# A change to a kernel

A Trainium2 kernel in raw Bass. Each change is traced through the code before it is run; then its result is given, and at the end why.

## The inputs

From the reference program:

~~~python
kernel_name = 'mk_flamingo_gated_d1_seqx_r4_2a0895'
~~~

The reference program's inputs, by name, type and shape:

~~~text
x: float32 [4, 512, 256]
ctx_1024: float32 [4, 64, 256]
g_xattn: float32 [1]
g_ffn: float32 [1]
L0_xattn_Wq: float32 [256, 1024]
L0_xattn_Wk: float32 [256, 1024]
L0_xattn_Wv: float32 [256, 1024]
L0_xattn_Wo: float32 [1024, 256]
L0_xattn_bo: float32 [256]
L0_ffn_W1: float32 [8, 256, 1024]
L0_ffn_b1: float32 [8, 1024]
L0_ffn_W2: float32 [8, 1024, 256]
L0_ffn_b2: float32 [8, 256]
L0_ffn_gate_W: float32 [256, 8]
L0_ffn_shared_W: float32 [256, 256]
L0_ffn_shared_b: float32 [256]
L0_ffn_gamma: float32 [256]
L0_ffn_beta: float32 [256]
~~~

## The kernel

This version passes the check below. Parts that the changes do not touch are left out, as marked.

~~~python
from contextlib import ExitStack
import numpy as np
import concourse.bass as bass
from concourse import mybir
P = 128
B, S, D = 4, 512, 256
NCTX = 64
HEADS, DH = 16, 64
INNER = HEADS * DH
EXPERTS, HID = 8, 1024
CHOICES = 2
TOKENS = B * S
TILES = TOKENS // P
TPB = S // P
DC = D // P
HC = HID // P
# ... lines 17 to 20 left out
BANK = 512
QUARTERS = 4
QW = DC * HID * 2 // QUARTERS
EARLY = 2
SPLIT_LEAD = 2
W_SCALE = 256.0
H_SCALE = 16.0
ACC_SCALE = 2.0
# ... lines 29 to 36 left out
AX = mybir.AxisListType.X
def build(nc, x, ctx_in, g_xattn, g_ffn, Wq, Wk, Wv, Wo, bo, W1, b1, W2, b2, gate_W, shared_W, shared_b,
          gamma, beta, out, xn2_dram, acc_dram):
    stack = ExitStack()
    with stack:
        def sb(name, shape, dt=f32):
            return stack.enter_context(nc.sbuf_tensor(name, shape, dt))
        def sem(name):
            return stack.enter_context(nc.semaphore(name))
        WE = sb("WE", [P, EXPERTS, QUARTERS * QW])
        W16 = WE[:, :, :].rearrange("p e n -> p (e n)").bitcast(f16).rearrange(
# ... lines 48 to 56 left out
        stage = sb("stage", [P, 2, QW])
        X = sb("X", [P, TILES, D])
        XR = sb("XR", [P, TILES * D])
        VBD = XR[:, :].rearrange("p (j b h k) -> p j b h k", j=JC, b=B, h=2)
        XN2T = XR[:, :].rearrange("p (t n) -> p t n", t=TILES)
        b2_bc = XR[:, 0:EXPERTS * D].rearrange("p (e n) -> p e n", e=EXPERTS)
        AT = sb("AT", [P, 4 * HID])
# ... lines 64 to 69 left out
        sm = AT[:, 3920:4080].rearrange("p (a t) -> p a t", t=TILES)
# ... lines 71 to 77 left out
        BUF = sb("BUF", [P, 2048])
# ... lines 79 to 82 left out
        xn_b = [BUF[:, 1024 + 256 * s:1280 + 256 * s] for s in range(2)]
        xnT_b = [BUF[:, 1536 + 256 * s:1792 + 256 * s].rearrange("p (c n) -> p c n", c=DC) for s in range(2)]
        eq_hi = BUF[:, 0:PAIRS * MTILES // 2].bitcast(f16).rearrange("p (n m) -> p n m", m=MTILES)
        cmp = BUF[0:1, 640:640 + MTILES * EXPERTS].rearrange("p (m e) -> p m e", e=EXPERTS)
        RT = [BUF[:, 1024 + 128 * n:1152 + 128 * n].rearrange("p (t e) -> p t e", e=EXPERTS) for n in range(5)]
# ... lines 88 to 94 left out
        sW = R2[:, 0:512].rearrange("p (c n) -> p c n", c=DC)
        sb_row = R2[0:1, 512:768]
# ... lines 97 to 101 left out
        res = R2[:, 1220:1732].rearrange("p (s n) -> p s n", s=2)
        b1_rows = R2[0:EXPERTS * HC, 1732:1732 + P]
        ident = sb("ident", [P, P])
        upper = sb("upper", [P, P], bf16)
        ones_b = sb("ones_b", [P, P], bf16)
        ones_row = sb("ones_row", [1, P])
        gW = sb("gW", [P, DC, EXPERTS])
        bo_bc = sb("bo_bc", [P, D])
        tgam = sb("tgam", [P, D])
        tbet = sb("tbet", [P, D])
        tg = sb("tg", [P, 2])
        b1T = sb("b1T", [P, EXPERTS * HC])
        st = sb("st", [P, TILES, 6])
        mv = sb("mv", [P, TILES, 2])
        rstd = sb("rstd", [P, TILES])
        nmr = sb("nmr", [P, TILES])
        st2 = sb("st2", [P, 2, 6])
        mv2 = sb("mv2", [P, 2, 2])
        ve2 = sb("ve2", [P, 2])
        rs2 = sb("rs2", [P, 2, 2])
        mhalf = sb("mhalf", [P, TILES])
# ... lines 123 to 129 stand in the diff
        iota_m = sb("iota_m", [P, MTILES])
        rank8 = sb("rank8", [P, EXPERTS])
        pad_row = sb("pad_row", [P, 1])
        etf = sb("etf", [1, MTILES])
        etile = sb("etile", [1, MTILES], i32)
        w16 = sb("w16", [P, 2, CHOICES, TILES], f16)
# ... lines 136 to 139 left out
        PS = stack.enter_context(nc.psum_tensor("PS", [P, 8, BANK], f32))
        S_ps = [PS[:, 0, :], PS[:, 1, :]]
        PT_ps = [PS[:, 2, :], PS[:, 3, :]]
        O_ps = PS[:, 4, 0:D]
        xT_ps, x2T_ps = PS[:, 5, 0:D], PS[:, 6, D:2 * D]
        G_ps = PS[:, 6, 0:TILES * EXPERTS]
        rank_ps = PS[:, 7, 0:TILES * EXPERTS]
        cnt_ps = PS[:, 6, 256:256 + EXPERTS]
        tab_ps = PS[:, 7, 256:256 + 3 * MTILES]
# ... lines 149 to 154 stand in the diff
        b1_mm, b1_ready = sem("b1_mm"), sem("b1_ready")
        tanh_ready, bo_ready, gb_ready = sem("tanh_ready"), sem("bo_ready"), sem("gb_ready")
        ln1_mv, ln1_ready = sem("ln1_mv"), sem("ln1_ready")
        s_mm, xT_mm, x2T_mm, pT_mm, o_mm, g_mm = [sem(n) for n in "s_mm xT_mm x2T_mm pT_mm o_mm g_mm".split()]
        xn_ready, xT_ready, exp_ready, pT_ready, xn2_ready, x2T_ready = [
            sem(n) for n in "xn_ready xT_ready exp_ready pT_ready xn2_ready x2T_ready".split()]
        mx_ready, shifted, sum_ready, rinv_ready, x2_ready, st2_ready, mv2_ready = [
            sem(n) for n in "mx_ready shifted sum_ready rinv_ready x2_ready st2_ready mv2_ready".split()]
        p_ready, bo_added, ve2_ready, pow2_ready, rstd2_ready = [
            sem(n) for n in "p_ready bo_added ve2_ready pow2_ready rstd2_ready".split()]
        st_xn2 = [sem(f"st_xn2_{s}") for s in range(2)]
        st_x2T = [sem(f"st_x2T_{s}") for s in range(2)]
        dchain, pchain = sem("dchain"), sem("pchain")
# ... lines 168 to 175 stand in the diff
        h_ready, y1_ready = sem("h_ready"), sem("y1_ready")
        xsTh_ready, gelu_done, gh_ready = sem("xsTh_ready"), sem("gelu_done"), sem("gh_ready")
        xsTl_ready, gl_ready, yb_ready, y_ready, gi_ready = [
            sem(n) for n in "xsTl_ready gl_ready yb_ready y_ready gi_ready".split()]
        last_scaled, last_lo, eq_ready, pool_oh, etile_ready = [
            sem(n) for n in "last_scaled last_lo eq_ready pool_oh etile_ready".split()]
        ld_f = [sem(f"ld_f{k}") for k in range(B)]
        f_last, f_cen, f_norm, f_gam, f_rstd, f_ve, f_pow, f_out, st_out = [
            sem(n) for n in "f_last f_cen f_norm f_gam f_rstd f_ve f_pow f_out st_out".split()]
        dve_waits, pool_waits = sem("dve_waits"), sem("pool_waits")
        block = stack.enter_context(nc.Block())
        def wait(eng, s, value):
            if not isinstance(value, int) or value > 0:
                eng.wait_ge(s, value)
# ... lines 190 to 192 left out
        def at(ap, i):
            if isinstance(i, int):
                return ap[:, i]
            one = ap[:, bass.ds(i, 1)]
            return one.rearrange("p o n -> p (o n)") if len(one.shape) == 3 else one
# ... lines 198 to 203 left out
        def col(ap, i):
            return ap[:, i:i + 1] if isinstance(i, int) else ap[:, bass.ds(i, 1)]
# ... lines 206 to 209 left out
        def quarter_of(e, v):
            if v < DC:
                w = W1[:, P * v:P * (v + 1), :]
            else:
                w = W2[:, QW // D * P * (v - DC):QW // D * P * (v - DC + 1), :]
            one = w[e] if isinstance(e, int) else w[bass.ds(e, 1)].rearrange("o r n -> (o r) n")
            return one if v < DC else one.rearrange("(j p) n -> p j n", p=P)
        def stage_of(s, v):
            return stage[:, s, :] if v < DC else stage[:, s, :].rearrange("p (j n) -> p j n", n=D)
        def split_high(act, q, s):
            wait(act, ldq[s], 16 * (q // 2 + 1) if isinstance(q, int) else 16 * q[0])
            k = q if isinstance(q, int) else q[1]
            dst = W16[:, :, 0, :]
            act.activation(at(dst, k), stage[:, s, :], ACT.Copy, scale=W_SCALE).then_inc(hi_done, 1)
        def split_low(dve, q, s):
            k = q if isinstance(q, int) else q[1]
            wait(dve, hi_done, k + 1)
            dve.scalar_tensor_tensor(at(W16[:, :, 1, :], k), stage[:, s, :], W_SCALE, at(W16[:, :, 0, :], k),
                                     ALU.mult, ALU.subtract).then_inc(lo_done, 1)
        def step_quarters(i, g, u):
            if isinstance(i, int):
                first = QUARTERS * EARLY
                own = [first + 2 * i, first + 2 * i + 1] if i < 2 else []
                return own + ([first + QUARTERS + i - SPLIT_LEAD] if i >= SPLIT_LEAD else [])
            k = i + QUARTERS * (EARLY + 1) - SPLIT_LEAD
            return [(g + (QUARTERS * (EARLY + 1) - SPLIT_LEAD) // 2 + 1, k)]
        KT0, QT0, A0 = 1, 1 + JC // 2, 1 + JC
# ... lines 237 to 242 stand in the diff
            wait(eng, pre_act, (n + 1) // 2)
        A_PEEL_END = 14
        def attention_steps(eng, step):
            for i in range(4):
# ... lines 247 to 262 left out
        def _(sp):
            def load(q):
                e, v = divmod(q, QUARTERS)
                wait(sp, lo_done, q - 1)
                sp.dma_start(stage_of(q % 2, v), quarter_of(e, v)).then_inc(ldq[q % 2], 16)
# ... lines 268 to 271 left out
            for b in range(B):
                sp.dma_start(X[:, TPB * b:TPB * (b + 1), :], x_t[:, TPB * b:TPB * (b + 1), :]).then_inc(ld_x, 16)
            sp.dma_start(Wv_sb, Wv.rearrange("(c p) n -> p c n", p=P)).then_inc(ld_wv, 16)
            sp.dma_start(Wo_sb, Wo.rearrange("(j p) n -> p j n", p=P)).then_inc(ld_wo, 16)
            first = QUARTERS * (EARLY + 1)
            for q in range(first):
                load(q)
            with sp.Fori(0, B) as b:
                for v in range(QUARTERS):
                    wait(sp, lo_done, 4 * b + (first + v - 1))
                    sp.dma_start(stage_of(v % 2, v), quarter_of(b + (EARLY + 1), v)).then_inc(ldq[v % 2], 16)
                    i = b * TPB + v
                    wait(sp, xn2_ready, i + 1)
                    sp.dma_start(at(xn2_rows, i), xn2_b[v % 2]).then_inc(st_xn2[v % 2], 16)
# ... lines 286 to 293 stand in the diff
                if t in (1, 3):
# ... lines 295 to 301 stand in the diff
            for s in range(2):
                sp.wait_ge(sc[s], 16 * ((MTILES - s + 1) // 2))
            for k in range(B):
                sp.dma_start(F[:, TPB * k:TPB * (k + 1), :], acc_rows[:, TPB * k:TPB * (k + 1), :]
                             ).then_inc(ld_f[k], 16)
            for k in range(B):
                sp.wait_ge(f_out, k + 1)
                wait(sp, f_last, sum(LAST_BY_DVE[:k + 1]))
                sp.dma_start(out_t[:, TPB * k:TPB * (k + 1), :], X[:, TPB * k:TPB * (k + 1), :]
# ... lines 311 to 314 left out
        def _(pool):
            pool.memset(ident[:, :], 0.0).then_inc(c_pool, 1)
            pool.memset(upper[:, :], 1.0).then_inc(c_pool, 1)
            pool.memset(ones_b[:, :], 1.0).then_inc(c_pool, 1)
            pool.memset(ones_row[:, :], 1.0).then_inc(c_pool, 1)
            pool.memset(res[:, 0, :], 0.0).then_inc(c_pool, 1)
            pool.memset(mhalf[:, :], -0.5).then_inc(c_half, 1)
            pool.wait_ge(c_pool, 5)
            pool.affine_select(out=ident[:, :], in_=ident[:, :], compare_op=ALU.not_equal, fill=1.0, base=0,
                               pattern=[[-1, P]], channel_multiplier=1).then_inc(c_ident, 1)
            pool.affine_select(out=upper[:, :], in_=upper[:, :], compare_op=ALU.is_gt, fill=0.0, base=0,
                               pattern=[[1, P]], channel_multiplier=-1).then_inc(c_pool, 1)
            pool.memset(XR[:, :], 0.0).then_inc(c_vbd, 1)
            pool.dma_start(acc_dram[TOKENS:TOKENS + P, :], res[:, 0, :]).then_inc(pad_acc, 16)
            pool.iota(tokid[:, :], pattern=[[P, TILES]], base=1, channel_multiplier=1,
                      allow_small_or_imprecise_dtypes=True).then_inc(c_pool, 1)
            pool.iota(iota_m[:, :], pattern=[[1, MTILES]], base=0, channel_multiplier=0,
                      allow_small_or_imprecise_dtypes=True).then_inc(c_pool, 1)
            pool.iota(rank8[:, :], pattern=[[-1, EXPERTS]], base=EXPERTS, channel_multiplier=0,
                      allow_small_or_imprecise_dtypes=True).then_inc(c_pool, 1)
            pool.iota(pad_row[:, :], pattern=[[0, 1]], base=TOKENS + 1, channel_multiplier=1,
                      allow_small_or_imprecise_dtypes=True).then_inc(c_pool, 1)
            pool.wait_ge(tanh_ready, 1)
            pool.wait_ge(ld_small, 16 * 6)
            pool.tensor_scalar(bo_bc[:, :], bo_bc[:, :], tg[:, 0:1], None, ALU.mult).then_inc(bo_ready, 1)
            pool.tensor_scalar(tgam[:, :], tgam[:, :], tg[:, 1:2], None, ALU.mult).then_inc(gb_ready, 1)
            pool.tensor_scalar(tbet[:, :], tbet[:, :], tg[:, 1:2], None, ALU.mult).then_inc(gb_ready, 1)
            pool.wait_ge(ln1_mv, 1)
            pool.wait_ge(c_half, 1)
            pool.tensor_tensor(rstd[:, :], nmr[:, :], mhalf[:, :], ALU.pow).then_inc(pchain, 1)
            pool.wait_ge(pchain, 1)
            pool.tensor_tensor(nmr[:, :], mv[:, :, 0], rstd[:, :], ALU.mult).then_inc(pchain, 1)
            pool.wait_ge(pchain, 2)
            pool.tensor_scalar(nmr[:, :], nmr[:, :], -1.0, None, ALU.mult).then_inc(ln1_ready, 1)
            pool.wait_ge(bo_ready, 1)
            def step(g, u):
                i = 2 * g + u
                static = isinstance(i, int)
                if not static or i < TILES:
                    wait(pool, xn_ready, i + 1)
                    pool.tensor_tensor(at(X, i), at(X, i), bo_bc[:, :], ALU.add).then_inc(bo_added, 1)
                    for h in range(2):
# ... lines 357 to 359 left out
                        pool.tensor_tensor(w, w, r, ALU.mult).then_inc(p_ready, 1)
# ... lines 361 to 375 left out
            pool.wait_ge(s_mm, 2 * TILES)
            pool.iota(iota_lo[:, :], pattern=[[1, P]], base=0, channel_multiplier=0,
                      allow_small_or_imprecise_dtypes=True).then_inc(c_pool, 1)
            pool.memset(cum[:, :, :], 0.0).then_inc(c_pool, 1)
            def last_low(v):
                q = QUARTERS * (EXPERTS - 1) + v
                pool.wait_ge(last_scaled, v + 1)
                pool.wait_ge(hi_done, q + 1)
# ... lines 384 to 413 left out
            def mix(g, u):
# ... lines 415 to 418 left out
                if not static or i >= 1:
# ... lines 420 to 423 left out
                    pool.indirect_dma_start(acc_dram, bass.IndirectOffsetOnAxis(ap=scol[s], axis=0), ys[:, s, :],
                                            None, compute_op=ALU.add).then_inc(sc[s], 16)
# ... lines 426 to 430 left out
            def add_residual(k):
                part = slice(TPB * k, TPB * (k + 1) - LAST_BY_DVE[k])
                pool.wait_ge(f_gam, k + 1)
                pool.tensor_tensor(X[:, part, :], X[:, part, :], F[:, part, :], ALU.add).then_inc(f_out, 1)
            for k in range(B):
                tiles = slice(TPB * k, TPB * (k + 1))
                pool.wait_ge(f_ve, k + 1)
                pool.tensor_tensor(rstd[:, tiles], nmr[:, tiles], mhalf[:, 0:TPB], ALU.pow).then_inc(f_pow, 1)
# ... lines 439 to 442 left out
        def _(act):
            act.dma_start(tg[:, 0:1], g_xattn.partition_broadcast(P)).then_inc(ld_small, 16)
            act.dma_start(tg[:, 1:2], g_ffn.partition_broadcast(P)).then_inc(ld_small, 16)
            act.dma_start(gW[:, :, :], gate_W.rearrange("(c p) n -> p c n", p=P)).then_inc(ld_small, 16)
            act.dma_start(bo_bc[:, :], bo.partition_broadcast(P)).then_inc(ld_small, 16)
            act.dma_start(tgam[:, :], gamma.partition_broadcast(P)).then_inc(ld_small, 16)
            act.dma_start(tbet[:, :], beta.partition_broadcast(P)).then_inc(ld_small, 16)
# ... lines 450 to 455 stand in the diff
                if n < QT0:
                    j = 2 * (n - KT0)
                    m = act.activation(KT[:, j:j + 2, :].rearrange("p j n -> p (j n)"), bank, ACT.Copy, scale=SCALE)
                elif n < A0:
                    j = 2 * (n - QT0)
                    m = act.activation(WqT[:, j:j + 2, :].rearrange("p j n -> p (j n)"), bank, ACT.Copy)
                elif n < VT0:
                    h = n - A0
                    for c in range(DC):
                        m = act.activation(A[:, c, :, NCTX * h:NCTX * (h + 1)],
                                           bank[:, D * c:D * (c + 1)].rearrange("p (b k) -> p b k", b=B), ACT.Copy)
                elif n < VO0:
                    j = 2 * (n - VT0)
                    act.wait_ge(c_vbd, 1)
                    for s in range(2):
                        for jj in range(2):
                            m = act.activation(VBD[DH * s:DH * (s + 1), j + jj, :, s, :],
                                               bank[DH * s:DH * (s + 1), D * jj:D * (jj + 1)].rearrange(
                                                   "p (b k) -> p b k", b=B), ACT.Copy)
                else:
                    b, j = divmod(2 * (n - VO0), JC)
                    m = act.activation(VO[:, b, j:j + 2, :].rearrange("p j n -> p (j n)"), bank, ACT.Copy)
                m.then_inc(pre_act, 1)
                if n == QT0 + 2:
                    act.wait_ge(ld_small, 16 * 6)
                    act.activation(tg[:, :], tg[:, :], ACT.Tanh).then_inc(tanh_ready, 1)
# ... lines 482 to 507 stand in the diff
                    act.activation(xn2_b[u], at(X, i - 2), ACT.Identity, bias=rs2[:, u, 1:2],
                                   scale=rs2[:, u, 0:1]).then_inc(xn2_ready, 1)
                if not static or 1 <= i <= TILES:
                    for h in range(2):
                        wait(act, pT_mm, 2 * i - 2 + h + 1)
                        wait(act, o_mm, i - 2)
                        act.activation(PT[:, v, 4 * h:4 * h + 4, :].rearrange("p j n -> p (j n)"), PT_ps[h],
                                       ACT.Copy).then_inc(pT_ready, 1)
                if scores:
                    wait(act, shifted, 2 * i + 1)
                    act.activation(E[:, u, 0:BANK], E[:, u, 0:BANK], ACT.Exp).then_inc(exp_ready, 1)
                if not static or i + 1 < TILES:
                    xT_evac(i + 1, v)
                if not static or i >= 2:
                    wait(act, x2T_mm, i - 1)
                    wait(act, st_x2T[u], 16 * (g - 1))
                    wait(act, g_mm, i - 3 if static else 0)
                    act.activation(xn2T_b[u][:, :, :].rearrange("p c n -> p (c n)"), x2T_ps, ACT.Copy
                                   ).then_inc(x2T_ready, 1)
# ... lines 527 to 555 stand in the diff
                act.activation(xsT16[:, 0].rearrange("p c n -> p (c n)"), PS[:, 5, 0:D], ACT.Copy
                               ).then_inc(xsTh_ready, 1)
            rows_high(0)
            def mix(g, u):
                i = 2 * g + u
                static = isinstance(i, int)
                def hidden(h):
                    wait(act, hT_mm, 2 * i + h + 1)
                    wait(act, gl_ready, 2 * i - 2 + h + 1)
                    for j in range(4 * h, 4 * h + 4):
                        m = act.activation(g32[:, j, :], PS[:, 2 + h, P * (j % 4):P * (j % 4 + 1)], ACT.Gelu,
                                           bias=b1T[:, bass.ds(e * HC + j, 1)], scale=1 / W_SCALE)
# ... lines 568 to 570 left out
                    act.activation(g16[:, 0, 4 * h:4 * h + 4, :].rearrange("p j n -> p (j n)"),
                                   g32[:, 4 * h:4 * h + 4, :].rearrange("p j n -> p (j n)"), ACT.Copy,
                                   scale=H_SCALE).then_inc(gh_ready, 1)
                if not static or i < MTILES:
                    e = act.value_load(col(etile, i), min_val=0, max_val=EXPERTS - 1)
# ... lines 576 to 581 left out
            for k in range(B):
                act.wait_ge(f_rstd, k + 1)
                for t in range(TPB * k, TPB * (k + 1) - LAST_BY_DVE[k]):
                    m = act.activation(F[:, t, :], F[:, t, :], ACT.Identity, bias=nmr[:, t:t + 1],
                                       scale=rstd[:, t:t + 1])
                m.then_inc(f_norm, 1)
# ... lines 588 to 594 stand in the diff
            def evac(n):
                dve.wait_ge(pre_mm, n + 1)
                bank = PS[:, n % 8, :]
                if n == 0:
                    m = dve.tensor_copy(cT[:, :, :].rearrange("p c n -> p (c n)"), bank)
                elif n < QT0:
                    j = 2 * (n - KT0)
                    m = dve.tensor_scalar(KT[:, j:j + 2, :].rearrange("p j n -> p (j n)"), bank, SCALE, None,
                                          ALU.mult)
                elif n < A0:
                    j = 2 * (n - QT0)
                    m = dve.tensor_copy(WqT[:, j:j + 2, :].rearrange("p j n -> p (j n)"), bank)
                elif n < VT0:
                    h = n - A0
                    for c in range(DC):
                        m = dve.tensor_copy(A[:, c, :, NCTX * h:NCTX * (h + 1)],
                                            bank[:, D * c:D * (c + 1)].rearrange("p (b k) -> p b k", b=B))
# ... lines 612 to 635 left out
            dve.tensor_scalar(nmr[:, :], mv[:, :, 1], LN_EPS, None, ALU.add).then_inc(ln1_mv, 1)
# ... lines 637 to 639 left out
            def step(g, u):
# ... lines 641 to 643 left out
                if not static or i < TILES:
                    for h in range(2):
                        s = S_ps[h].rearrange("p (a k) -> p a k", k=NCTX)
                        m8 = mx[:, u, 8 * h:8 * h + 8]
                        wait(dve, s_mm, 2 * i + h + 1)
                        dve.tensor_reduce(m8, s, AX, ALU.max).then_inc(mx_ready, 1)
                        wait(dve, mx_ready, 2 * i + h + 1)
                        wait(dve, pT_mm, 2 * i - 4 + h + 1)
                        dve.tensor_tensor(E[:, u, BANK * h:BANK * (h + 1)].rearrange("p (a k) -> p a k", k=NCTX), s,
                                          m8.unsqueeze(2).to_broadcast([P, 8, NCTX]), ALU.subtract
                                          ).then_inc(shifted, 1)
                    for h in range(2):
                        wait(dve, exp_ready, 2 * i + h + 1)
                        r8 = rsum[:, u, 8 * h:8 * h + 8]
                        dve.tensor_reduce(r8, E[:, u, BANK * h:BANK * (h + 1)].rearrange("p (a k) -> p a k", k=NCTX),
                                          AX, ALU.add).then_inc(sum_ready, 1)
# ... lines 660 to 665 stand in the diff
                    dve.scalar_tensor_tensor(at(X, i - 1), O_ps, tg[:, 0:1], at(X, i - 1), ALU.mult, ALU.add
                                             ).then_inc(x2_ready, 1)
                    wait(dve, x2_ready, i)
                    alone(dve, g, dve_waits)
                    dve.bn_stats(st2[:, v, :], at(X, i - 1)).then_inc(st2_ready, 1)
                    wait(dve, st2_ready, i)
# ... lines 672 to 711 stand in the diff
            link(dve.tensor_copy(cum[:, 0, EXPERTS:], cnti[:, 1, :]))
            for n in range(3):
                link(dve.tensor_tensor(cum[:, n + 1, EXPERTS:], cum[:, n, EXPERTS:],
# ... lines 715 to 720 stand in the diff
            for k, oh in ((0, oh1), (1, oh2)):
                link(dve.tensor_tensor(tmp2, tmp, oh, ALU.mult))
                link(dve.tensor_reduce(pos[:, k, :], tmp2, AX, ALU.add))
            link(dve.tensor_copy(posi[:, 0, :], pos[:, :, :].rearrange("p k t -> p (k t)")))
            dve.tensor_scalar(posi[:, 1, :], posi[:, 0, :], P - 1, None, ALU.bitwise_and)
            link(dve.tensor_scalar(posi[:, 2, :], posi[:, 0, :], 7, None, ALU.logical_shift_right))
            link(dve.tensor_copy(lohi[:, :, :], posi[:, 1:3, :]))
            for s in range(2):
                dve.wait_ge(st_xn2[s], 16 * TILES // 2)
                dve.wait_ge(st_x2T[s], 16 * TILES // 2)
# ... lines 731 to 740 left out
            for n in range(0, PAIRS, 8):
                NM = [P, 8, P]
                dve.tensor_tensor(OH_lo[:, n:n + 8, :], iota_lo[:, :].unsqueeze(1).to_broadcast(NM),
                                  lohi[:, 0, n:n + 8].unsqueeze(2).to_broadcast(NM), ALU.is_equal
                                  ).then_inc(oh_ready, 1)
            dve.wait_ge(tab_mm, 1)
# ... lines 747 to 752 left out
            dve.tensor_scalar(sidx[:, :], tab[:, 2, :], -1.0, None, ALU.add).then_inc(route_ready, 1)
            dve.wait_ge(route_ready, 1)
            def token_numbers(i, s, r):
                wait(dve, ga[s], 16 * r)
                dve.tensor_copy(gcol[s], col(gidx, i)).then_inc(gi_ready, 1)
            def rows_low(i):
                wait(dve, xsTh_ready, i + 1)
                dve.tensor_tensor(xsT16[:, 1].rearrange("p c n -> p (c n)"), PS[:, 5, 0:D],
                                  xsT16[:, 0].rearrange("p c n -> p (c n)"), ALU.subtract).then_inc(xsTl_ready, 1)
# ... lines 762 to 767 left out
            dve.tensor_scalar(etile[:, :], etf[:, :], -1.0, None, ALU.add).then_inc(etile_ready, 1)
            dve.wait_ge(etile_ready, 1)
            rows_low(0)
            def mix(g, u):
                i = 2 * g + u
                static = isinstance(i, int)
                def hidden_low(h):
                    wait(dve, gh_ready, 2 * i + h + 1)
                    part = slice(4 * h, 4 * h + 4)
                    dve.scalar_tensor_tensor(g16[:, 1, part, :].rearrange("p j n -> p (j n)"),
                                             g32[:, part, :].rearrange("p j n -> p (j n)"), H_SCALE,
                                             g16[:, 0, part, :].rearrange("p j n -> p (j n)"), ALU.mult,
                                             ALU.subtract).then_inc(gl_ready, 1)
                if not static or i + 2 < MTILES:
                    token_numbers(i + 2, u, g + 1)
                if not static or i < MTILES:
                    for h in range(2):
                        wait(dve, h_mm, 2 * i + h + 1)
                        wait(dve, hT_mm, 2 * i - 2 + h + 1)
                        dve.tensor_copy(h32[:, BANK * h:BANK * (h + 1)], PS[:, h, :]).then_inc(h_ready, 1)
                if not static or i + 1 < MTILES:
                    rows_low(i + 1)
                if not static or i >= 1:
# ... lines 791 to 796 left out
                    dve.scalar_tensor_tensor(ys[:, s, :], PS[:, 4, 0:D], 1 / (W_SCALE * H_SCALE), at(b2_bc, e),
                                             ALU.mult, ALU.add).then_inc(y1_ready, 1)
                    dve.tensor_copy(scol[s], col(sidx, i - 1))
                    wait(dve, y1_ready, i)
                    dve.scalar_tensor_tensor(ys[:, s, :], PS[:, 4, D:2 * D], 1 / (W_SCALE * H_SCALE), ys[:, s, :],
                                             ALU.mult, ALU.add).then_inc(yb_ready, 1)
# ... lines 803 to 811 left out
            def statistics(k):
# ... lines 813 to 822 left out
                for t in own(k):
                    dve.scalar_tensor_tensor(F[:, t, :], F[:, t, :], mv[:, t, 0:1], tgam[:, :], ALU.subtract,
                                             ALU.mult).then_inc(f_cen, 1)
# ... lines 826 to 830 left out
            def finish(k):
                for t in own(k):
                    dve.wait_ge(f_cen, sum(LAST_BY_DVE[:k + 1]))
                    dve.wait_ge(x_beta, B)
                    dve.scalar_tensor_tensor(X[:, t, :], F[:, t, :], rstd[:, t:t + 1], X[:, t, :], ALU.mult,
                                             ALU.add).then_inc(f_last, 1)
# ... lines 837 to 850 left out
        def _(pe):
# ... lines 852 to 876 left out
            for n in range(QT0, A0):
                bank = claim(n)
                j = 2 * (n - QT0)
                for jj in range(2):
                    for c in range(DC):
                        m = pe.transpose(bank[:, D * jj + P * c:D * jj + P * (c + 1)],
                                         Wq_sb[:, c, P * (j + jj):P * (j + jj + 1)], ident[:, :])
                m.then_inc(pre_mm, 1)
            evacuated(pe, A0 - 1)
            for n in range(A0, VT0, 2):
                j = (n - A0) // 2
                banks = [claim(n), claim(n + 1)]
                for c in range(DC):
                    for s in range(2):
                        rows = slice(DH * s, DH * (s + 1))
                        m = pe.matmul(banks[s][:, D * c:D * (c + 1)], WqT[rows, j, P * c:P * (c + 1)],
                                      KT[rows, j, :], start=True, stop=True)
                m.then_inc(pre_mm, 2)
            pe.wait_ge(ld_wv, 16)
            for n in range(VT0, VO0):
# ... lines 897 to 903 stand in the diff
                    m = pe.matmul(bank[:, D * jj:D * (jj + 1)],
# ... lines 905 to 922 stand in the diff
                static = isinstance(i, int)
                def scores(h):
                    b = batch_of(g, u)
                    if h == 0:
                        wait(pe, xT_ready, i + 1)
                    wait(pe, shifted, 2 * i - 2 + h + 1)
                    for c in range(DC):
                        a = A[:, c, :, BANK * h:BANK * (h + 1)]
                        m = pe.matmul(S_ps[h], xnT_b[u][:, c, :], at(a, b), start=(c == 0), stop=(c == DC - 1))
# ... lines 932 to 937 stand in the diff
                        wait(pe, pT_ready, 2 * i - 4 + h + 1)
                        for j in range(4):
                            c0 = BANK * h + P * j
                            m = pe.transpose(PT_ps[h][:, P * j:P * (j + 1)], E[:, v, c0:c0 + P], ident[:, :])
                        m.then_inc(pT_mm, 1)
                if not static or i < TILES:
# ... lines 944 to 949 stand in the diff
                    for c in range(DC):
                        m = pe.transpose(x2T_ps[:, P * c:P * (c + 1)], xn2_b[u][:, P * c:P * (c + 1)], ident[:, :])
                    m.then_inc(x2T_mm, 1)
                if not static or 1 <= i <= TILES:
                    b = batch_of(g, u - 1)
                    wait(pe, x2_ready, i - 1)
                    for j in range(JC):
                        if j % 4 == 0:
                            wait(pe, pT_ready, 2 * i - 2 + j // 4 + 1)
                        m = pe.matmul(O_ps, PT[:, v, j, :], at(VO[:, :, j, :], b), start=(j == 0),
                                      stop=(j == JC - 1))
                    m.then_inc(o_mm, 1)
                if not static or i >= 2:
                    wait(pe, x2T_ready, i - 1)
                    k = i - 2
                    gate = (G_ps[:, EXPERTS * k:EXPERTS * (k + 1)] if static
                            else G_ps[:, bass.ds(k * EXPERTS, EXPERTS)])
                    for c in range(DC):
# ... lines 968 to 1000 stand in the diff
                if k == TILES:
                    pe.wait_ge(pool_oh, 3)
# ... lines 1003 to 1010 stand in the diff
            def transpose_rows(g, u):
                i = 2 * g + u
                wait(pe, ga[u], 16 * (g + 1))
                wait(pe, xsTl_ready, i)
                for c in range(DC):
                    m = pe.transpose(PS[:, 5, P * c:P * (c + 1)], xs[:, u, P * c:P * (c + 1)], ident[:, :])
                m.then_inc(xsT_mm, 1)
            transpose_rows(0, 0)
            pe.wait_ge(z_gelu, TILES)
            HIGH, LOW = 0, 1
            def mix(g, u):
                i = 2 * g + u
                static = isinstance(i, int)
                if not static or i < MTILES:
                    e = pe.value_load(col(etile, i), min_val=0, max_val=EXPERTS - 1)
# ... lines 1026 to 1078 left out
~~~

## The check

Each version is built for the chip and then run in the instruction-level simulator with its race detector on. The run must end, and the outputs must be finite and agree with the reference within bounds. A version can fail by a data race, a semaphore race, a deadlock, NaN or inf, wrong values, a read of memory that it has not written, or a refusal by the build. The simulator fills memory that was never written with NaN and refuses most reads of bytes that still belong to an earlier tile. The race detector takes semaphore waits and drains, with what follows from them, as order. Queue order serves between TensorE's matmuls and transposes, except in the row-tile case below; on another engine it does not order a compute instruction's write after an earlier compute instruction's read, whatever the distance. It also counts as data races, when nothing orders them, two engines on one PSUM bank and 32-partition quadrant, reads included; two matmuls from different row tiles of one tiling mode into one bank and quadrant; and two Pool instructions in which different Q7 cores both read or both write the same 16 partitions, the cores being counted from each operand's start partition. A wait on an engine's compute instruction covers its earlier compute instructions. Most reads of SBUF or PSUM bytes last written under another tensor's name are refused, padding included.

## Change 1, to the kernel above

~~~diff
--- before.py
+++ after.py
@@ -123,7 +123,9 @@
         mx = sb("mx", [P, 2, HEADS])
         rsum = sb("rsum", [P, 2, HEADS])
         rinv = sb("rinv", [P, 2, HEADS])
+        Msum = sb("Msum", [P, EXPERTS], bf16)
         M_bf = sb("M_bf", [P, TILES, EXPERTS], bf16)
+        share = sb("share", [P, TILES])
         wtok = sb("wtok", [P, CHOICES, TILES])
         pos = sb("pos", [P, CHOICES, TILES])
         tokid = sb("tokid", [P, TILES])
@@ -149,6 +151,7 @@
         ld_ctx, ld_wk, ld_wq, ld_wv, ld_wo, ld_x, ld_small, ld_b2, ld_b1, ld_shared = [
             sem(n) for n in "ld_ctx ld_wk ld_wq ld_wv ld_wo ld_x ld_small ld_b2 ld_b1 ld_shared".split()]
         ldq = [sem(f"ldq{s}") for s in range(2)]
+        ld_last = [sem(f"ld_last{v}") for v in range(QUARTERS)]
         hi_done, lo_done = sem("hi_done"), sem("lo_done")
         c_pool, c_ident, c_vbd, c_half = sem("c_pool"), sem("c_ident"), sem("c_vbd"), sem("c_half")
         pre_mm, pre_dve, pre_act = sem("pre_mm"), sem("pre_dve"), sem("pre_act")
@@ -168,8 +171,8 @@
         z_mm, z_gelu, x_beta = sem("z_mm"), sem("z_gelu"), sem("x_beta")
         st_acc = [sem(f"st_acc{s}") for s in range(2)]
         pad_acc = sem("pad_acc")
-        lg_ready, pexp_ready, M_ready, cnt_mm, rank_mm, oh_ready, tab_mm, route_ready = [
-            sem(n) for n in "lg_ready pexp_ready M_ready cnt_mm rank_mm oh_ready tab_mm route_ready".split()]
+        lg_ready, pexp_ready, M_ready, Msum_ready, cnt_mm, rank_mm, oh_ready, tab_mm, route_ready = [
+            sem(n) for n in "lg_ready pexp_ready M_ready Msum_ready cnt_mm rank_mm oh_ready tab_mm route_ready".split()]
         ga = [sem(f"ga{s}") for s in range(2)]
         sc = [sem(f"sc{s}") for s in range(2)]
         xsT_mm, h_mm, hT_mm, y_mm = [sem(n) for n in "xsT_mm h_mm hT_mm y_mm".split()]
@@ -237,6 +240,7 @@
         VT0 = A0 + HEADS
         VO0 = VT0 + JC // 2
         GROUPS = VO0 + B * JC // 2
+        X_GROUP = GROUPS - 3
         SPLIT_FROM = GROUPS - 4 * QUARTERS * EARLY
         def evacuated(eng, n):
             wait(eng, pre_dve, n // 2 + 1)
@@ -286,8 +290,6 @@
                     wait(sp, x2T_ready, i + 1)
                     sp.dma_start(at(XN2T, i), xn2T_b[v % 2][:, :, :].rearrange("p c n -> p (c n)")
                                  ).then_inc(st_x2T[v % 2], 16)
-            for q in range(QUARTERS * (EXPERTS - 1), QUARTERS * EXPERTS - 2):
-                load(q)
             for t in range(TILES):
                 sp.wait_ge(z_gelu, t + 1)
                 sp.dma_start(acc_rows[:, t, :], res[:, t % 2]).then_inc(st_acc[t % 2], 16)
@@ -295,7 +297,7 @@
                     q = QUARTERS * EXPERTS - 2 + t // 2
                     sp.wait_ge(last_lo, t // 2 + 1)
                     sp.dma_start(stage_of(q % 2, q % QUARTERS), quarter_of(EXPERTS - 1, q % QUARTERS)
-                                 ).then_inc(ldq[q % 2], 16)
+                                 ).then_inc(ld_last[q % QUARTERS], 16)
             sp.wait_ge(z_mm, TILES)
             sp.dma_start(b2_bc, b2.rearrange("e n -> (e n)").partition_broadcast(P)
                          .rearrange("p (e n) -> p e n", e=EXPERTS)).then_inc(ld_b2, 16)
@@ -450,6 +452,15 @@
             act.dma_start(b1_rows[:, :], b1.rearrange("e (j p) -> (e j) p", p=P)).then_inc(ld_b1, 16)
             act.dma_start(sW[:, :, :], shared_W.rearrange("(c p) n -> p c n", p=P)).then_inc(ld_shared, 16)
             act.dma_start(sb_row[:, :], shared_b.rearrange("(a n) -> a n", a=1)).then_inc(ld_shared, 16)
+            def ln1(i, s):
+                wait(act, xT_mm, i - 1)
+                act.activation(xn_b[s][:, :], at(X, i), ACT.Identity, bias=col(nmr, i), scale=col(rstd, i)
+                               ).then_inc(xn_ready, 1)
+            def xT_evac(i, s):
+                wait(act, xT_mm, i + 1)
+                wait(act, s_mm, 2 * (i - 1))
+                act.activation(xnT_b[s][:, :, :].rearrange("p c n -> p (c n)"), xT_ps, ACT.Copy
+                               ).then_inc(xT_ready, 1)
             for n in range(1, GROUPS, 2):
                 act.wait_ge(pre_mm, n + 1)
                 bank = PS[:, n % 8, :]
@@ -482,26 +493,23 @@
                 if n >= SPLIT_FROM and (n - SPLIT_FROM) % 4 in (0, 1) and (n - SPLIT_FROM) // 4 < QUARTERS * EARLY:
                     q = (n - SPLIT_FROM) // 4
                     split_high(act, q, q % 2)
-            act.wait_ge(b1_mm, 1)
-            act.activation(b1T[:, :], PS[:, 7, 0:EXPERTS * HC], ACT.Copy).then_inc(b1_ready, 1)
-            act.wait_ge(ln1_ready, 1)
-            def ln1(i, s):
-                wait(act, xT_mm, i - 1)
-                act.activation(xn_b[s][:, :], at(X, i), ACT.Identity, bias=col(nmr, i), scale=col(rstd, i)
-                               ).then_inc(xn_ready, 1)
-            def xT_evac(i, s):
-                wait(act, xT_mm, i + 1)
-                wait(act, s_mm, 2 * (i - 1))
-                act.activation(xnT_b[s][:, :, :].rearrange("p c n -> p (c n)"), xT_ps, ACT.Copy
-                               ).then_inc(xT_ready, 1)
-            ln1(0, 0)
+                if n == X_GROUP - 2:
+                    act.wait_ge(ln1_ready, 1)
+                    ln1(0, 0)
+                    ln1(1, 1)
             xT_evac(0, 0)
-            ln1(1, 1)
             def step(g, u):
                 i = 2 * g + u
                 v = 1 - u
                 static = isinstance(i, int)
                 scores = not static or i < TILES
+                if static and i == TILES + 1:
+                    for q in step_quarters(i, g, u):
+                        split_high(act, q, q % 2)
+                    for v2 in range(2):
+                        q = QUARTERS * (EXPERTS - 1) + v2
+                        wait(act, lo_done, q - 1)
+                        act.dma_start(stage_of(q % 2, v2), quarter_of(EXPERTS - 1, v2)).then_inc(ld_last[v2], 16)
                 if not static or i >= 2:
                     wait(act, rstd2_ready, i - 1)
                     wait(act, st_xn2[u], 16 * (g - 1))
@@ -527,29 +535,36 @@
                 if scores:
                     wait(act, shifted, 2 * i + 2)
                     act.activation(E[:, u, BANK:], E[:, u, BANK:], ACT.Exp).then_inc(exp_ready, 1)
-                for q in step_quarters(i, g, u):
-                    split_high(act, q, u if not static or i >= SPLIT_LEAD else q % 2)
+                if not static or i <= TILES:
+                    for q in step_quarters(i, g, u):
+                        split_high(act, q, u if not static or i >= SPLIT_LEAD else q % 2)
                 if not static or i + 2 < TILES:
                     ln1(i + 2, u)
             attention_steps(act, step)
             def last_high(v):
                 q = QUARTERS * (EXPERTS - 1) + v
-                split_high(act, q, q % 2)
+                act.wait_ge(ld_last[v], 16)
+                act.activation(W16[:, q, 0, :], stage[:, q % 2, :], ACT.Copy, scale=W_SCALE).then_inc(hi_done, 1)
                 act.activation(stage[:, q % 2, :], stage[:, q % 2, :], ACT.Copy, scale=W_SCALE
                                ).then_inc(last_scaled, 1)
+            last_high(0)
             act.wait_ge(lg_ready, 1)
-            act.activation(RT[0], RT[0], ACT.Exp).then_inc(pexp_ready, 1)
-            last_high(0)
+            act.activation(share[:, :], share[:, :], ACT.Exp).then_inc(pexp_ready, 1)
+            last_high(1)
             act.wait_ge(pad_acc, 16)
             for t in range(TILES):
-                act.wait_ge(z_mm, t + 1)
+                if t % 2 == 0:
+                    act.wait_ge(z_mm, t + 2)
                 if t >= 2:
                     act.wait_ge(st_acc[t % 2], 16 * (t // 2))
-                act.activation(res[:, t % 2], PS[:, t % 4, 0:D], ACT.Gelu).then_inc(z_gelu, 1)
-                if t in (1, 4, 6):
-                    last_high(1 + (1, 4, 6).index(t))
+                act.activation(res[:, t % 2], PS[:, t // 2 % 4, D * (t % 2):D * (t % 2 + 1)], ACT.Gelu).then_inc(z_gelu, 1)
+                if t in (3, 6):
+                    last_high(1 + t // 3)
+                if t == 11:
+                    act.wait_ge(b1_mm, 1)
+                    act.activation(b1T[:, :], PS[:, 5, 0:EXPERTS * HC], ACT.Copy).then_inc(b1_ready, 1)
+            act.wait_ge(b1_ready, 1)
             act.wait_ge(etile_ready, 1)
-            act.wait_ge(b1_ready, 1)
             def rows_high(i):
                 wait(act, xsT_mm, i + 1)
                 wait(act, h_mm, 2 * i)
@@ -588,7 +603,11 @@
         @block.vector
         def _(dve):
             chain = [0]
-            def link(ins):
+            def link(ins, other=None):
+                if other is not None:
+                    ins.then_inc(other, 1)
+                    dve.wait_ge(other, 1)
+                    return
                 chain[0] += 1
                 ins.then_inc(dchain, 1)
                 dve.wait_ge(dchain, chain[0])
@@ -660,6 +679,10 @@
                         wait(dve, sum_ready, 2 * i + h + 1)
                         wait(dve, p_ready, 2 * i - 4 + h + 1)
                         dve.reciprocal(rinv[:, u, 8 * h:8 * h + 8], r8).then_inc(rinv_ready, 1)
+                if static and i >= TILES:
+                    for k in ((i, i + 1) if i == TILES else ()):
+                        for q in step_quarters(k, g, u):
+                            split_low(dve, q, q % 2)
                 if not static or 1 <= i <= TILES:
                     wait(dve, o_mm, i)
                     wait(dve, bo_added, i)
@@ -672,40 +695,33 @@
                     wait(dve, rstd2_ready, i - 2)
                     alone(dve, g, dve_waits)
                     dve.bn_aggr(mv2[:, v, :], st2[:, v, :]).then_inc(mv2_ready, 1)
-                for q in step_quarters(i, g, u):
-                    split_low(dve, q, u if not static or i >= SPLIT_LEAD else q % 2)
+                if not static or i < TILES:
+                    for q in step_quarters(i, g, u):
+                        split_low(dve, q, u if not static or i >= SPLIT_LEAD else q % 2)
             attention_steps(dve, step)
             TE = [P, TILES, EXPERTS]
             L = G_ps.rearrange("p (t e) -> p t e", e=EXPERTS)
-            prob, oh1, oh2, tmp, tmp2 = RT[0], RT[1], RT[2], RT[3], RT[4]
-            lmax, ssum, sinv, m1, m2, c1, c2, den = [sm[:, n, :] for n in range(8)]
+            oh1, oh2, tmp, tmp2 = RT[1], RT[2], RT[3], RT[4]
+            m1, m2, c1, c2, den, sinv = [sm[:, n, :] for n in range(6)]
             r8 = rank8[:, :].unsqueeze(1).to_broadcast(TE)
             def per_token(a):
                 return a.unsqueeze(2).to_broadcast(TE)
-            dve.wait_ge(g_mm, TILES)
-            dve.wait_ge(c_pool, 12)
-            link(dve.tensor_reduce(lmax, L, AX, ALU.max))
-            dve.tensor_tensor(prob, L, per_token(lmax), ALU.subtract).then_inc(lg_ready, 1)
-            dve.wait_ge(pexp_ready, 1)
-            link(dve.tensor_reduce(ssum, prob, AX, ALU.add))
-            link(dve.reciprocal(sinv, ssum))
-            link(dve.tensor_tensor(prob, prob, per_token(sinv), ALU.mult))
             def largest(p, m, c, oh):
                 link(dve.tensor_reduce(m, p, AX, ALU.max))
                 link(dve.tensor_tensor(tmp, p, per_token(m), ALU.is_equal))
                 link(dve.tensor_tensor(tmp, tmp, r8, ALU.mult))
                 link(dve.tensor_reduce(c, tmp, AX, ALU.max))
                 link(dve.tensor_tensor(oh, r8, per_token(c), ALU.is_equal))
-            largest(prob, m1, c1, oh1)
-            link(dve.scalar_tensor_tensor(tmp2, oh1, -2.0, prob, ALU.mult, ALU.add))
+            dve.wait_ge(g_mm, TILES)
+            dve.wait_ge(c_pool, 12)
+            largest(L, m1, c1, oh1)
+            link(dve.scalar_tensor_tensor(tmp2, oh1, -1e30, L, ALU.mult, ALU.add))
             largest(tmp2, m2, c2, oh2)
-            dve.tensor_tensor(M_bf[:, :, :], oh1, oh2, ALU.add).then_inc(M_ready, 1)
-            link(dve.tensor_tensor(den, m1, m2, ALU.add))
-            link(dve.reciprocal(sinv, den))
-            dve.scalar_tensor_tensor(wtok[:, 0, :], m1, ACC_SCALE, sinv, ALU.mult, ALU.mult)
-            link(dve.scalar_tensor_tensor(wtok[:, 1, :], m2, ACC_SCALE, sinv, ALU.mult, ALU.mult))
-            link(dve.tensor_copy(w16[:, 0], wtok[:, :, :]))
-            link(dve.tensor_tensor(w16[:, 1], wtok[:, :, :], w16[:, 0], ALU.subtract))
+            link(dve.tensor_tensor(M_bf[:, :, :], oh1, oh2, ALU.add), M_ready)
+            with nc.allow_low_precision(reason="whole numbers up to TILES are exact"):
+                dve.tensor_reduce(Msum[:, :], M_bf[:, :, :].rearrange("p t e -> p e t"), AX, ALU.add
+                                  ).then_inc(Msum_ready, 1)
+            dve.tensor_tensor(share[:, :], m2, m1, ALU.subtract).then_inc(lg_ready, 1)
             dve.wait_ge(cnt_mm, 1)
             link(dve.tensor_scalar(cnti[:, 0, :], cnt_ps, float(P - 1), None, ALU.add))
             link(dve.tensor_scalar(cnti[:, 1, :], cnti[:, 0, :], 7, None, ALU.logical_shift_right))
@@ -715,6 +731,13 @@
                                        cum[:, n, EXPERTS - 2 ** n:2 * EXPERTS - 2 ** n], ALU.add))
             first = cum[:, 3, EXPERTS - 1:2 * EXPERTS - 1]
             link(dve.tensor_scalar(base8[:, :], first, float(P), None, ALU.mult))
+            dve.wait_ge(pexp_ready, 1)
+            link(dve.tensor_scalar(den, share[:, :], 1.0, None, ALU.add))
+            link(dve.reciprocal(sinv, den))
+            dve.tensor_scalar(wtok[:, 0, :], sinv, ACC_SCALE, None, ALU.mult)
+            link(dve.scalar_tensor_tensor(wtok[:, 1, :], share[:, :], ACC_SCALE, sinv, ALU.mult, ALU.mult))
+            link(dve.tensor_copy(w16[:, 0], wtok[:, :, :]))
+            link(dve.tensor_tensor(w16[:, 1], wtok[:, :, :], w16[:, 0], ALU.subtract))
             dve.wait_ge(rank_mm, 1)
             link(dve.tensor_tensor(tmp, rank_ps.rearrange("p (t e) -> p t e", e=EXPERTS),
                                    base8[:, :].unsqueeze(1).to_broadcast(TE), ALU.add))
@@ -897,7 +920,16 @@
                 project(n, Wv_sb, 2 * (n - VT0))
             pe.wait_ge(ld_wo, 16)
             evacuated(pe, VO0 - 1)
+            def transpose_x(i, s):
+                wait(pe, xn_ready, i + 1)
+                wait(pe, xT_ready, i)
+                for c in range(DC):
+                    m = pe.transpose(xT_ps[:, P * c:P * (c + 1)], xn_b[s][:, P * c:P * (c + 1)], ident[:, :])
+                m.then_inc(xT_mm, 1)
             for n in range(VO0, GROUPS):
+                if n == X_GROUP:
+                    pe.wait_ge(pre_act, GROUPS - 8 - (GROUPS - 8) // 2)
+                    transpose_x(0, 0)
                 bank = claim(n)
                 b, j = divmod(2 * (n - VO0), JC)
                 for jj in range(2):
@@ -905,18 +937,20 @@
                                   VBD[:, j + jj, b].rearrange("p h k -> p (h k)"), Wo_sb[:, j + jj, :],
                                   start=True, stop=True)
                 m.then_inc(pre_mm, 1)
-            evacuated(pe, GROUPS - 1)
-            pe.wait_ge(ld_b1, 16)
-            pe.transpose(PS[:, 7, 0:EXPERTS * HC], b1_rows[:, :], ident[0:EXPERTS * HC, 0:EXPERTS * HC]
-                         ).then_inc(b1_mm, 1)
+            def shared(t):
+                z = PS[:, t // 2 % 4, D * (t % 2):D * (t % 2 + 1)]
+                if t in (0, 2):
+                    pe.wait_ge(shifted, 2 * TILES)
+                elif t in (4, 6):
+                    pe.wait_ge(pT_ready, 2 * TILES)
+                elif t % 2 == 0:
+                    pe.wait_ge(z_gelu, t - 6)
+                pe.matmul(z, ones_row[:, :], sb_row[:, :], start=True, stop=False)
+                for c in range(DC):
+                    m = pe.matmul(z, XN2T[:, t, P * c:P * (c + 1)], sW[:, c, :], start=False, stop=(c == DC - 1))
+                m.then_inc(z_mm, 1)
+            evacuated(pe, 8 * (GROUPS // 8) + 1)
             pe.wait_ge(ld_small, 16 * 6)
-            def transpose_x(i, s):
-                wait(pe, xn_ready, i + 1)
-                wait(pe, xT_ready, i)
-                for c in range(DC):
-                    m = pe.transpose(xT_ps[:, P * c:P * (c + 1)], xn_b[s][:, P * c:P * (c + 1)], ident[:, :])
-                m.then_inc(xT_mm, 1)
-            transpose_x(0, 0)
             def step(g, u):
                 i = 2 * g + u
                 v = 1 - u
@@ -932,6 +966,11 @@
                     m.then_inc(s_mm, 1)
                 if not static or i < TILES:
                     scores(0)
+                if static and i == 1:
+                    evacuated(pe, GROUPS - 1)
+                if static and i == TILES + 1:
+                    shared(1)
+                    shared(2)
                 if not static or 1 <= i <= TILES:
                     for h in range(2):
                         wait(pe, p_ready, 2 * i - 2 + h + 1)
@@ -944,6 +983,12 @@
                     scores(1)
                 if not static or i + 1 < TILES:
                     transpose_x(i + 1, v)
+                if static and i == TILES:
+                    pe.wait_ge(c_pool, 6)
+                    pe.wait_ge(ld_shared, 16 * 2)
+                    for s in range(2):
+                        pe.wait_ge(st_x2T[s], 16 * (TILES // 2 - 2))
+                    shared(0)
                 if not static or i >= 2:
                     wait(pe, xn2_ready, i - 1)
                     wait(pe, x2T_ready, i - 2)
@@ -968,33 +1013,26 @@
                         m = pe.matmul(gate, xn2T_b[u][:, c, :], gW[:, c, :], start=(c == 0), stop=(c == DC - 1))
                     m.then_inc(g_mm, 1)
             attention_steps(pe, step)
-            for s in range(2):
-                pe.wait_ge(st_x2T[s], 16 * TILES // 2)
-            pe.wait_ge(c_pool, 12)
-            pe.wait_ge(ld_shared, 16 * 2)
-            def shared(t):
-                z = PS[:, t % 4, 0:D]
-                if t >= 4:
-                    pe.wait_ge(z_gelu, t - 3)
-                pe.matmul(z, ones_row[:, :], sb_row[:, :], start=True, stop=False)
-                for c in range(DC):
-                    m = pe.matmul(z, XN2T[:, t, P * c:P * (c + 1)], sW[:, c, :], start=False, stop=(c == DC - 1))
-                m.then_inc(z_mm, 1)
-            for t in range(4):
+            for t in range(3, 8):
                 shared(t)
             pe.wait_ge(M_ready, 1)
-            for t in range(TILES):
-                m = pe.matmul(cnt_ps, ones_b[:, :], M_bf[:, t, :], start=(t == 0), stop=(t == TILES - 1))
-            m.then_inc(cnt_mm, 1)
             Mf = M_bf[:, :, :].rearrange("p t e -> p (t e)")
             n = TILES * EXPERTS
             pe.matmul(rank_ps, upper[:, :], Mf, start=True, stop=False, skip_group_check=True)
             for t in range(1, TILES):
+                if t == TILES // 4:
+                    pe.wait_ge(Msum_ready, 1)
+                    pe.matmul(cnt_ps, ones_b[:, :], Msum[:, :], start=True, stop=True).then_inc(cnt_mm, 1)
                 m = pe.matmul(rank_ps[:, EXPERTS * t:], ones_b[:, :], Mf[:, 0:n - EXPERTS * t], start=False,
                               stop=(t == TILES - 1), skip_group_check=True)
             m.then_inc(rank_mm, 1)
-            for t in range(4, 12):
+            for s in range(2):
+                pe.wait_ge(st_x2T[s], 16 * TILES // 2)
+            for t in range(8, 13):
                 shared(t)
+            pe.wait_ge(ld_b1, 16)
+            pe.transpose(PS[:, 5, 0:EXPERTS * HC], b1_rows[:, :], ident[0:EXPERTS * HC, 0:EXPERTS * HC]
+                         ).then_inc(b1_mm, 1)
             for k in range(PAIRS):
                 if k % 8 == 0:
                     pe.wait_ge(oh_ready, k // 8 + 1)
@@ -1003,8 +1041,9 @@
                 m = pe.matmul(tab_ps, OH_lo[:, k, :], RH[:, k, :, :].rearrange("p a m -> p (a m)"), start=(k == 0),
                               stop=(k == PAIRS - 1))
             m.then_inc(tab_mm, 1)
-            for t in range(12, TILES):
+            for t in range(13, TILES):
                 shared(t)
+            pe.wait_ge(b1_ready, 1)
             pe.wait_ge(etile_ready, 1)
             pe.wait_ge(lo_done, QUARTERS * (EXPERTS - 1))
             pe.wait_ge(last_lo, QUARTERS)
~~~

### Trace

1. Hunks in order.
- SBUF: new `Msum` (bf16, P x 8) and `share` (fp32, P x 16).
- Semaphores: four `ld_last`, one `Msum_ready`.
- Constants: `X_GROUP = GROUPS - 3`.
- SP: the load loop for the last expert's first two quarters is removed. The later two move from `ldq` to `ld_last`.
- ACT: `ln1` and `xT_evac` are defined earlier. The `b1T` copy moves from bank 7 to bank 5 and to t == 11. The calls `ln1(0, 0)` and `ln1(1, 1)` go inside the evacuation loop. `step` issues two stage loads at i == 17. `last_high`, the softmax and the shared Gelu loop are rewritten, with two tiles per bank.
- DVE: `link` gains `other`. The split of quarters 26 and 27 moves. Routing works on `L` directly, with `share` in place of the full softmax.
- PE: the first x transpose moves into the last precompute groups. `shared` starts in the attention tail. Counting uses `Msum`. The b1 transpose moves to bank 5.

2. Values of the group constants. The line defining JC is left out, but its size is fixed by printed lines. `XR` has TILES * D = 4096 columns, viewed as `(j b h k)` with b = 4 and h = 2. The evacuation of 256 columns as `"p (b k) -> p b k", b=B` gives k = 64. So j = 4096 / (4 * 2 * 64) = 8, and JC = 8. Then KT0 = 1, QT0 = 5, A0 = 9, VT0 = 9 + 16 = 25, VO0 = 25 + 4 = 29, GROUPS = 29 + 16 = 45. X_GROUP = 42 and SPLIT_FROM = 45 - 32 = 13.

3. Is bank 5 free for the early `transpose_x(0, 0)`? PE does it at n == 42, before `claim(42)`. Bank 5 is `xT_ps`, and its last group is 37 (37 % 8 = 5); 45 does not exist. Group 37 is odd, so ACT evacuates it as its 19th group. PE waits `pre_act >= GROUPS - 8 - (GROUPS - 8) // 2` = 37 - 18 = 19. The bank is released by that line.

4. Who supplies `xn_ready` for that transpose? `transpose_x(0, 0)` begins with `wait(pe, xn_ready, i + 1)`, that is xn_ready >= 1. The only printed increment is in `ln1`: `.then_inc(xn_ready, 1)`. Callers in the new version are the two calls under `if n == X_GROUP - 2:` and `ln1(i + 2, u)` inside `step`. The old unconditional `ln1(0, 0)` and `ln1(1, 1)` after the loop are deleted.

The enclosing ACT loop is `for n in range(1, GROUPS, 2):`. First trips are n = 1, 3, 5; a middle trip is 23; the last ones are 39, 41, 43. The guard compares with X_GROUP - 2 = 40. No trip has n = 40, since every n is odd. Could the parity be misread? `evacuated` waits `pre_dve` for n // 2 + 1 and `pre_act` for (n + 1) // 2, which is DVE on even groups and ACT on odd ones. SPLIT_FROM = 13 with remainder 0 also hits odd n in this loop. The parity stands. The body under the guard never gets emitted.

5. Following the machine from there. PE reaches n == 42 after issuing group 41, passes the `pre_act` wait once ACT has evacuated 37, then waits for xn_ready >= 1. ACT evacuates 39 and 41 (pre_mm >= 40 and 42 are supplied), then at n = 43 runs `act.wait_ge(pre_mm, n + 1)`, needing 44. PE has produced pre_mm = 42 and cannot issue groups 42 and 43 until its wait passes. DVE, at `evac(42)`, needs pre_mm >= 43. Even past n = 43, ACT's next line is `xT_evac(0, 0)`, whose `wait(act, xT_mm, 1)` needs the same transpose. The `ln1(i + 2, u)` calls lie in `step`, behind it. Nothing can increment `xn_ready`: PE, ACT and DVE wait in a ring.

6. Can another engine break the ring? Pool increments `ln1_ready`, not `xn_ready`, and its `step` itself waits `xn_ready` >= 1. SP only loads and stores. The ACT lines between the loop and `step` all stand in the diff, so no unseen `ln1` call is there. The stall is the same on every schedule.

7. Could a build refusal come first? `Msum` is a bf16 reduction wrapped in `nc.allow_low_precision`, over an SBUF view stepped in the free dimension, legal for VectorE. It adds 16 bytes, and `share` adds 64 bytes per partition; some buffers are left out, so the total cannot be formed, but growth is small. Five more semaphores go against the 256 on the core, of which some are reserved. In `largest(L, ...)` the one tensor input from PSUM is paired with the broadcast of `m1` in SBUF, which satisfies the PSUM page's limit of one PSUM tensor input. `scalar_tensor_tensor(tmp2, oh1, -1e30, L, ...)` also has one. No refusal shows.

8. Could a race come earlier than group 42? The new code executed before the stall is only definitions, the `pre_act` wait and the issue of loads already present. The removed `b1_mm` block came after the loop. No new access precedes the stall.

9. Remaining places, briefly. At i = 16, `step_quarters` gives 8 + 4 + 14 = 26, and 27 at i = 17. DVE lowers both at i == TILES; ACT raises 26 at the end of step 16 and 27 at the start of step 17. Does ACT step 16 depend on DVE beyond its own split? It needs rstd2_ready >= 15, for tile 14, whose `bn_aggr` ran in DVE step 15. That closes without a cycle. ACT's later loads wait lo_done >= 27 and 28, covering the prior tenants of slots 0 and 1.

10. Shared tiles: t = 0, 1 share bank 0 and t = 2, 3 bank 1, guarded by `shifted >= 32`; t = 4 to 7 use banks 2 and 3, guarded by `pT_ready >= 32`. From t = 8 the wait `z_gelu >= t - 6` gives 2, so both halves of bank 0 are read. ACT waits `z_mm >= t + 2` on even t, so PE has left a bank before ACT reads it. Each half's `start=True` follows completion of the other half's group, so clearing written-bits does no harm.

11. Routing: the ratio exp(m2 - m1) gives weights 1 / (1 + share) and share / (1 + share), equal to the normalised top-two softmax. Its values would agree, but none is reached.

12. Weighing. The certain fault is the guard `n == X_GROUP - 2` with value 40 in a loop over odd n. It removes the first two `ln1` calls, and PE's wait on `xn_ready` at group 42 can never be met. Nothing else found precedes it. The forecast is a deadlock, with PE, ACT, DVE and Pool stalled before attention begins.

Verdict before the run: it deadlocks (chance of passing: 3 in 100).

### Result

The version deadlocked.

~~~text
DeadlockException: Deadlock detected!
simulate(): machine quiescent with 59 timeline(s) still parked — deadlock:
  core 0 I-1873: parked on SemWait { wait: SyncWait { sync_type: semaphore, id: 122, ant_name: Some("pre_mm"), wait_mode: sem_ge_imm, wait_value: Some(43), wait_reg: None }, receive_overhead_ns: 7 }
  core 0 I-270: parked on SemWait { wait: SyncWait { sync_type: semaphore, id: 138, ant_name: Some("xn_ready"), wait_mode: sem_ge_imm, wait_value: Some(1), wait_reg: None }, receive_overhead_ns: 35 }
[cut]
~~~

## Trying a fix

Step 4 of the trace found this fault. The parked `xn_ready` wait for 1 is Pool's in its `step`, and the `pre_mm` wait for 43 is DVE's `evac(42)`; the message is cut after them. The repair must emit both `ln1` calls on an odd trip at or before 41.

~~~diff
--- before.py
+++ after.py
@@ -494,5 +494,5 @@
                     q = (n - SPLIT_FROM) // 4
                     split_high(act, q, q % 2)
-                if n == X_GROUP - 2:
+                if n == X_GROUP - 3:
                     act.wait_ge(ln1_ready, 1)
                     ln1(0, 0)
~~~

The guard becomes 39, a trip the ACT loop makes, so `ln1(0, 0)` raises `xn_ready` before PE needs it at group 42. ACT's wait for `ln1_ready` now sits inside the loop. It is met only if DVE raises `ln1_mv` before `evac(42)`, which rests on left-out lines, as does the freedom of `xn_b` from operands of the last groups. The later waits and bank hand-overs that are printed count out, so a pass is likely. Chance of passing: 80 in 100.

The patched version passed the check.

The run confirms that the guard at 39 cures the fault; the patched version was not run on a chip. Nothing of the change is given up. By the printed waits the guard `X_GROUP - 1`, 41, which is also odd, would be another place; it was not run. The sentence that the repair must emit both `ln1` calls at or before 41 was too strict: only `ln1(0, 0)` feeds PE's wait at group 42, and `ln1(1, 1)` could have stayed after `xT_evac(0, 0)`, as before the change. "The parked `xn_ready` wait for 1 is Pool's" is likely, not printed: PE's `transpose_x(0, 0)` has the same wait. The forecast named its guesses about left-out lines; the pass bears out the order of `ln1_mv`.

## Why change 1 failed

The deciding rule comes from the code: a wait whose only increments stand behind it can never be met. Before the change, both `ln1` calls stood after the ACT loop with no guard, and PE's first transpose came after its own group loop. The Trainium skill's page on debugging hangs names unsatisfiable semaphore waits as a cause of hangs, so a chip would hang too (not run).

The trace in hindsight. The verdict before the run was right. Step 4 decided it, and step 5 gave the stall; strictly, its ring is PE and ACT, with DVE parked behind PE. Recounting gives the same JC = 8, GROUPS = 45, `pre_act` 19, quarters 26 and 27, and stage waits 27 and 28. Step 2 inferred JC from printed shapes because its definition is left out. Step 7 could not form the space total for the same reason; that the failing version was built settles it. The matters of steps 9 to 11 were not reached in the failing run; the pass of the patched version settles them for the check. No second fault showed.

To carry over. When code moves into an unrolled loop under an `if n == ...` guard, work out the guard's value and confirm that the loop's start and stride reach it. Then check that each wait fed by the moved code still has an increment ahead of it.
